# A change to a kernel

A Trainium2 kernel in raw Bass. Each change is traced through the code before it is run; then its result is given, and at the end why.

## The inputs

From the reference program:

~~~python
kernel_name = 'mk_recurrent_d1_jaxref_r2_0768df'
_drawn_inputs = setup_inputs
def setup_inputs(seed: int=0):
    np.random.seed(seed)
    _w = jnp.asarray
    def _L0_attn_setup():
        import jax, jax.numpy as jnp
        import numpy as np
        B, T, D, R = (8, 1024, 1024, 4)
        key = jax.random.key(seed)
        ks = jax.random.split(key, 9)
        u = jax.random.normal(ks[0], (B, T, D), dtype=jnp.float32)
        a = 3.0 + 0.2 * jax.random.uniform(ks[1], (D,), dtype=jnp.float32)
        b = 0.02 * jax.random.normal(ks[2], (D,), dtype=jnp.float32)
        c = 0.02 * jax.random.normal(ks[3], (D,), dtype=jnp.float32)
        d = 0.02 * jax.random.normal(ks[4], (D,), dtype=jnp.float32)
        gate_w = jax.random.normal(ks[5], (D, D), dtype=jnp.float32) / np.float32(np.sqrt(D))
        gate_b = jnp.zeros((D,), dtype=jnp.float32)
        d_lr_u = 0.02 * jax.random.normal(ks[6], (D, R), dtype=jnp.float32)
        d_lr_v = 0.02 * jax.random.normal(ks[7], (R, D), dtype=jnp.float32)
        return {'u': u, 'a': a, 'b': b, 'c': c, 'd': d, 'gate_w': gate_w, 'gate_b': gate_b, 'd_lr_u': d_lr_u, 'd_lr_v': d_lr_v}
    _L0_attn_in = _L0_attn_setup()
    def _L0_ffn_setup():
        import jax, jax.numpy as jnp
        import numpy as np
        TOP_K = 2
        key = jax.random.key(seed)
        ks = jax.random.split(key, 5)
        B, S, D, INTER, E = (4, 1024, 1024, 1024, 8)
        x = jax.random.normal(ks[0], (B, S, D), dtype=jnp.float32)
        w1 = jax.random.normal(ks[1], (INTER, D), dtype=jnp.float32) * (1.0 / np.sqrt(D))
        w3 = jax.random.normal(ks[2], (INTER, INTER), dtype=jnp.float32) * (1.0 / np.sqrt(INTER))
        w2 = jax.random.normal(ks[3], (D, INTER), dtype=jnp.float32) * (1.0 / np.sqrt(INTER))
        wr = jax.random.normal(ks[4], (E, D), dtype=jnp.float32) * (1.0 / np.sqrt(D))
        return {'x': x, 'w1': w1, 'w3': w3, 'w2': w2, 'wr': wr}
    _L0_ffn_in = _L0_ffn_setup()
    _d = {'L0_attn_u': _L0_attn_in['u'], 'L0_attn_a': _L0_attn_in['a'], 'L0_attn_b': _L0_attn_in['b'], 'L0_attn_c': _L0_attn_in['c'], 'L0_attn_d': _L0_attn_in['d'], 'L0_attn_gate_w': _L0_attn_in['gate_w'], 'L0_attn_gate_b': _L0_attn_in['gate_b'], 'L0_attn_d_lr_u': _L0_attn_in['d_lr_u'], 'L0_attn_d_lr_v': _L0_attn_in['d_lr_v'], 'L0_ffn_w1': _L0_ffn_in['w1'], 'L0_ffn_w3': _L0_ffn_in['w3'], 'L0_ffn_w2': _L0_ffn_in['w2'], 'L0_ffn_wr': _L0_ffn_in['wr']}
    _x0 = _d['L0_attn_u']
    _d['L0_attn_u'] = jax.random.normal(jax.random.fold_in(jax.random.key(seed), 1), (4, 1024, 1024), dtype=_x0.dtype)
    del _x0
    return _d
def setup_inputs(seed=0):
    import zlib
    import numpy as np
    out = dict(_drawn_inputs(seed))
    spreads = {'L0_attn_gate_b': (0.0, 0.8)}
    factors = {'L0_attn_a': 8.0,
     'L0_attn_b': 8.0,
     'L0_attn_c': 8.0,
     'L0_attn_gate_w': 4.385,
     'L0_attn_d_lr_u': 8.0,
     'L0_attn_d_lr_v': 8.0,
     'L0_ffn_w1': 7.842,
     'L0_ffn_w3': 2.955,
     'L0_ffn_wr': 8.0}
    for name, (base, spread) in spreads.items():
        noise = np.random.default_rng([zlib.crc32(name.encode()), seed]).standard_normal(out[name].shape)
        drawn = base * np.exp(spread * noise) if base else spread * noise
        out[name] = jnp.asarray(drawn.astype(out[name].dtype))
    for name, factor in factors.items():
        out[name] = (out[name] * factor).astype(out[name].dtype)
    return out
~~~

## The kernel

This version passes the check below.

~~~python
from contextlib import ExitStack
import concourse.bass as bass
from concourse import mybir
P = 128
D = 1024
KT = D // P
TOK = 4096
SEQ = 1024
CH = 512
NCH = TOK // CH
TPC = CH // P
E = 8
RANK = 4
EPS = 1e-5
SLOTS = 3
F32 = mybir.dt.float32
F32R = mybir.dt.float32r
U32 = mybir.dt.uint32
ALU = mybir.AluOpType
ACT = mybir.ActivationFunctionType
AX = mybir.AxisListType
CA, CB, CC, CD, CG, CU, CV, CW, CN = 0, 8, 16, 24, 32, 40, 72, 104, 168
class Waiter:
    def __init__(self, eng):
        self.eng = eng
        self.seen = {}
    def __call__(self, sem, value):
        if value > self.seen.get(id(sem), 0):
            self.seen[id(sem)] = value
            self.eng.wait_ge(sem, value)
def plan():
    visits = []
    for t in range(TPC):
        visits.append((t, "X", False))
    for t in range(TPC, 2 * TPC):
        visits.append((t, "H", False))
    for t in range(TPC, TOK // P):
        visits.append((t, "X", True))
    weights = [("g", q, h) for h in range(2) for q in range(KT // 2)]
    weights += [(m, k, 0) for m in ("w1", "w3", "w2") for k in range(KT)]
    groups, steps = [], []
    second = []
    def mm(*g):
        groups.append(g)
        steps.append(("MM", len(groups) - 1))
        if g[0] == "L2":
            second.append(len(groups) - 1)
    def s(*a):
        steps.append(a)
    s("XA", 0)
    for v in range(TPC):
        if v + 1 < TPC:
            s("XA", v + 1)
        s("XB", v)
        s("XT", v)
    for w in range(KT // 2):
        s("W", w)
    for e in range(KT):
        if e < KT // 2:
            s("W", KT // 2 + e)
        if e == 2:
            s("XA", TPC)
        if 3 <= e < 7:
            s("XB", TPC + e - 3)
            if e < 6:
                s("XA", TPC + e - 2)
        mm("G", 0, e)
        if 3 <= e < 7:
            s("XT", TPC + e - 3)
    for e in range(KT):
        s("W", KT + e)
        mm("G", 1, e)
    for c in range(NCH):
        nxt = 2 * TPC + c * TPC
        for f in range(KT):
            if f == KT - 1 and c + 1 < NCH:
                s("XA", nxt)
            mm("L1", c, f)
            if c == 0:
                s("W", 2 * KT + f)
                if f < 4:
                    s(f"AT{f}", 0)
            if f == 0 and c > 0:
                s("PH", 8 * c - 1)
            if f == 4:
                s("LG", c)
            if f == 5:
                s("RA", c)
            if f == 6:
                s("RB", c)
        if c + 1 < NCH:
            for j in range(TPC):
                s("XB", nxt + j)
                if j + 1 < TPC:
                    s("XA", nxt + j + 1)
                for h in range(2):
                    mm("L2", c, j, h)
                    if j + h > 0:
                        s("PH", 8 * c + 2 * j + h - 1)
                    if h == 0:
                        s("XT", nxt + j)
            continue
        for n in range(2 * TPC):
            mm("L2", c, n % TPC, n // TPC)
            s("W", 3 * KT + n)
            if n > 0:
                s("PH", 8 * c + n - 1)
            if n in (2, 3):
                s("Y8", n - 2)
            if n == TPC + 1:
                s("FT", 0)
    s("FM", 0)
    s("PH", 8 * NCH - 1)
    s("FT", 1)
    s("FM", 1)
    return visits, weights, groups, second, steps
def program(nc, x, gwT, w1T, w3T, w2T, small, out):
    visits, weights, groups, second, steps = plan()
    gat = {g: n for n, g in enumerate(groups)}
    items = [(s[0], s[1]) for s in steps if s[0] in ("XA", "W")]
    ring_of = {it: n for n, it in enumerate(items)}
    w_dram = {"g": gwT, "w1": w1T, "w3": w3T, "w2": w2T}
    t_need = [2 * TPC] + [2 * TPC * (c + 2) for c in range(1, NCH)]
    with ExitStack() as ctx:
        def sb(name, shape, dt=F32):
            return ctx.enter_context(nc.sbuf_tensor(name, shape, dt))
        def sem(name):
            return ctx.enter_context(nc.semaphore(name))
        W1h, W1l = sb("W1h", [P, KT, D], F32R), sb("W1l", [P, KT, D], F32R)
        W3h, W3l = sb("W3h", [P, KT, D], F32R), sb("W3l", [P, KT, D], F32R)
        Xh, Xl = sb("Xh", [P, KT, CH], F32R), sb("Xl", [P, KT, CH], F32R)
        Hh, Hl = sb("Hh", [P, KT, CH], F32R), sb("Hl", [P, KT, CH], F32R)
        ring = sb("ring", [P, SLOTS, D])
        xn = sb("xn", [P, D])
        tmp = sb("tmp", [P, 2, CH])
        h2h, h2l = sb("h2h", [P, CH], F32R), sb("h2l", [P, CH], F32R)
        lg16 = sb("lg16", [16, CH])
        cst = sb("cst", [P, CN])
        ident = sb("ident", [P, P])
        ones = sb("ones", [P, P])
        two = sb("two", [16, E])
        iota = sb("iota", [P, E])
        wrr = sb("wrr", [P, KT, 2 * E], F32R)
        st = sb("st", [P, 2, 12])
        mv = sb("mv", [P, 2, 2])
        ve = sb("ve", [P, 2])
        rs = sb("rs", [P, 2])
        mhalf = sb("mhalf", [P, 1])
        L = sb("L", [P, TPC, E])
        m8 = sb("m8", [P, TPC, E])
        ix = sb("ix", [P, TPC, E], U32)
        ixf = sb("ixf", [P, TPC, 2])
        dl = sb("dl", [P, TPC])
        th = sb("th", [P, TPC])
        g12 = sb("g12", [P, 2, TPC])
        Pa = sb("Pa", [P, TPC, E])
        Pb = sb("Pb", [P, TPC, E])
        Pr = sb("Pr", [P, TPC, 2 * E], F32R)
        hb = sb("hb", [P, KT])
        aa = sb("aa", [P, KT])
        us = sb("us", [P, 2, KT])
        um = sb("um", [P, KT])
        pr = sb("pr", [P, KT, RANK])
        prs = sb("prs", [P, RANK])
        rr = sb("rr", [P, RANK])
        de = sb("de", [P, KT])
        ug8 = sb("ug8", [P, KT, E])
        Gt = sb("Gt", [P, KT, E])
        Gi = sb("Gi", [P, KT, E])
        y = sb("y", [P, KT, E])
        oh, ol = wrr[:, :, 0:E], wrr[:, :, E:2 * E]
        main = [ctx.enter_context(nc.psum_tensor(f"main{i}", [P, CH], F32)) for i in range(3)]
        tb = [ctx.enter_context(nc.psum_tensor(f"tb{i}", [P, CH], F32)) for i in range(2)]
        lgp = ctx.enter_context(nc.psum_tensor("lgp", [P, CH], F32))
        acc = [ctx.enter_context(nc.psum_tensor(f"acc{i}", [P, CH], F32)) for i in range(2)]
        s_ld = [sem(f"s_ld{i}") for i in range(SLOTS)]
        s_st = [sem(f"s_st{i}") for i in range(SLOTS)]
        s_cp = sem("s_cp")
        s_cst = sem("s_cst")
        s_id = sem("s_id")
        s_po = sem("s_po")
        s_hb = sem("s_hb")
        s_wrh = sem("s_wrh")
        s_wr = sem("s_wr")
        s_dv = sem("s_dv")
        s_mv = sem("s_mv")
        s_rs = sem("s_rs")
        s_xn = sem("s_xn")
        s_T = sem("s_T")
        s_thi = sem("s_thi")
        s_tlo = sem("s_tlo")
        s_whi = sem("s_whi")
        s_wlo = sem("s_wlo")
        s_mm = sem("s_mm")
        s_ev = sem("s_ev")
        s_lo = sem("s_lo")
        s_ph = sem("s_ph")
        s_lg = sem("s_lg")
        s_lge = sem("s_lge")
        s_lgt = sem("s_lgt")
        s_lgc = sem("s_lgc")
        s_dl = sem("s_dl")
        s_th = sem("s_th")
        s_p = sem("s_p")
        s_um = sem("s_um")
        s_ra = sem("s_ra")
        s_att = sem("s_att")
        s_y = sem("s_y")
        s_yt = sem("s_yt")
        s_ye = sem("s_ye")
        s_x8 = sem("s_x8")
        s_f = sem("s_f")
        s_fa = sem("s_fa")
        s_fv = sem("s_fv")
        s_out = sem("s_out")
        NI, NV, NW = len(items), len(visits), len(weights)
        slot_of = [n % SLOTS for n in range(NI)]
        x8_slot, fin_slot = NI % SLOTS, (NI + 1) % SLOTS
        x8 = ring[0:E, x8_slot, :]
        fin = ring[0:E, fin_slot, :]
        y8 = xn[0:E, :]
        fps = [main[(len(groups) + 1 + h) % 3] for h in range(2)]
        def lgo(i):
            return lgp[:, 4 * i * E:4 * (i + 1) * E].rearrange("p (k e) -> p k e", e=E)
        def loaded(wait, it):
            n = ring_of[it]
            wait(s_ld[n % SLOTS], 16 * (n // SLOTS + 1))
        def dest(v):
            t, where, _ = visits[v]
            hi, lo = (Xh, Xl) if where == "X" else (Hh, Hl)
            return hi, lo, (t % TPC) * P
        def w_cut(w):
            m, k, h = weights[w]
            if m == "g":
                return slice(2 * k, 2 * k + 2), slice(h * CH, (h + 1) * CH)
            return slice(k, k + 1), slice(0, D)
        def w_src(w):
            ks, cs = w_cut(w)
            return w_dram[weights[w][0]].rearrange("(k p) n -> p k n", p=P)[:, ks, cs]
        def w_ring(w):
            ks, _ = w_cut(w)
            return ring[:, slot_of[ring_of[("W", w)]], :].rearrange("p (k n) -> p k n", k=ks.stop - ks.start)
        def w_dst(w):
            ks, cs = w_cut(w)
            hi, lo = (W1h, W1l) if weights[w][0] in ("w1", "w2") else (W3h, W3l)
            return hi[:, ks, cs], lo[:, ks, cs]
        def gate_x(c):
            return (Xh, Xl) if c == 0 else (Hh, Hl)
        block = ctx.enter_context(nc.Block())
        @block.sync
        def _(eng):
            wait = Waiter(eng)
            stored = [0] * SLOTS
            def store(n):
                kind, i = items[n]
                if kind != "XA" or not visits[i][2]:
                    return
                t = visits[i][0]
                loaded(wait, items[n])
                eng.dma_start(out[t * P:(t + 1) * P, :], ring[:, slot_of[n], :]).then_inc(s_st[slot_of[n]], 16)
                stored[slot_of[n]] += 16
            def free(n):
                if n < SLOTS:
                    return
                kind, i = items[n - SLOTS] if n - SLOTS < NI else (None, 0)
                if kind == "XA":
                    wait(s_xn, i + 1)
                    if stored[n % SLOTS]:
                        wait(s_st[n % SLOTS], stored[n % SLOTS])
                elif kind == "W":
                    wait(s_wlo, i + 1)
            for n in range(NI):
                free(n)
                kind, i = items[n]
                if kind == "XA":
                    t = visits[i][0]
                    dst, src = ring[:, slot_of[n], :], x[t * P:(t + 1) * P, :]
                else:
                    dst, src = w_ring(i), w_src(i)
                eng.dma_start(dst, src).then_inc(s_ld[slot_of[n]], 16)
                if n >= 1:
                    store(n - 1)
                if (kind, i) == ("W", 2 * KT - 1):
                    eng.dma_start(out[E:CH, :], x[E:CH, :]).then_inc(s_cp, 16)
            store(NI - 1)
            free(NI)
            eng.dma_start(x8, x[0:E, :]).then_inc(s_x8, 16)
            for h in range(2):
                wait(s_f, 3 + h)
                eng.dma_start(out[0:E, h * CH:(h + 1) * CH], fin[:, h * CH:(h + 1) * CH]).then_inc(s_out, 16)
            wait(s_cp, 16)
            for q in range(SLOTS):
                wait(s_st[q], stored[q])
            wait(s_out, 32)
        @block.gpsimd
        def _(eng):
            wait = Waiter(eng)
            eng.memset(ident[:, :], 0.0).then_inc(s_po, 1)
            eng.memset(ones[:, :], 1.0).then_inc(s_id, 1)
            eng.memset(two[:, :], 0.0).then_inc(s_po, 1)
            eng.memset(mhalf[:, :], -0.5).then_inc(s_po, 1)
            wait(s_po, 2)
            eng.affine_select(out=ident[:, :], in_=ident[:, :], compare_op=ALU.not_equal, fill=1.0,
                              base=0, pattern=[[-1, P]], channel_multiplier=1).then_inc(s_id, 1)
            eng.affine_select(out=two[:, :], in_=two[:, :], compare_op=ALU.not_equal, fill=1.0,
                              base=0, pattern=[[-1, E]], channel_multiplier=1).then_inc(s_po, 1)
            wait(s_po, 4)
            eng.affine_select(out=two[:, :], in_=two[:, :], compare_op=ALU.not_equal, fill=1.0,
                              base=-E, pattern=[[-1, E]], channel_multiplier=1).then_inc(s_id, 1)
            eng.iota(iota[:, :], pattern=[[1, E]], base=0, channel_multiplier=0,
                     allow_small_or_imprecise_dtypes=True).then_inc(s_id, 1)
            n = 4
            for v in range(NV):
                b = v % 2
                wait(s_mv, v + 1)
                eng.tensor_scalar(ve[:, b:b + 1], mv[:, b, 1:2], EPS, None, ALU.add).then_inc(s_po, 1)
                n += 1
                wait(s_po, n)
                eng.tensor_tensor(rs[:, b:b + 1], ve[:, b:b + 1], mhalf[:, :], ALU.pow).then_inc(s_rs, 1)
        @block.scalar
        def _(eng):
            wait = Waiter(eng)
            eng.dma_start(cst[:, :], small).then_inc(s_cst, 16)
            wait(s_cst, 16)
            eng.activation(hb[:, :], cst[:, CG:CG + KT], ACT.Copy, scale=0.5).then_inc(s_hb, 1)
            eng.activation(aa[:, :], cst[:, CA:CA + KT], ACT.Tanh).then_inc(s_hb, 1)
            eng.activation(wrr[:, :, 0:E], cst[:, CW:CW + KT * E].rearrange("p (k e) -> p k e", e=E),
                           ACT.Copy).then_inc(s_wrh, 1)
            for kind, i in steps:
                if kind == "W":
                    m = weights[i][0]
                    loaded(wait, (kind, i))
                    if m == "w3":
                        wait(s_mm, gat[("G", 1, KT - 1)] + 1)
                    if m == "w2":
                        wait(s_mm, gat[("L1", NCH - 1, KT - 1)] + 1)
                    eng.activation(w_dst(i)[0], w_ring(i), ACT.Copy).then_inc(s_whi, 1)
                elif kind == "XT":
                    hi, lo, t0 = dest(i)
                    for h in range(2):
                        wait(s_T, 2 * i + h + 1)
                        eng.activation(hi[:, 4 * h:4 * h + 4, t0:t0 + P],
                                       tb[h][:, :].rearrange("p (k t) -> p k t", t=P), ACT.Copy).then_inc(s_thi, 1)
                elif kind == "MM":
                    g = groups[i]
                    wait(s_mm, i + 1)
                    if i >= 2:
                        wait(s_lo, i - 1)
                    ps = main[i % 3][:, :]
                    if g[0] == "G":
                        e = g[2]
                        wait(s_hb, 1)
                        eng.activation(tmp[:, i % 2, :], ps, ACT.Tanh, bias=hb[:, e:e + 1], scale=0.5).then_inc(s_ev, 1)
                        continue
                    eng.activation(tmp[:, i % 2, :], ps, ACT.Silu)
                    if g[0] == "L1":
                        hi = Hh[:, g[2], :]
                    else:
                        hi = h2h[:, :]
                        wait(s_ph, second.index(i))
                    eng.activation(hi, ps, ACT.Silu).then_inc(s_ev, 1)
                elif kind == "LG":
                    wait(s_lg, i + 1)
                    eng.activation(lg16[:, :], lgp[0:16, :], ACT.Copy).then_inc(s_lge, 1)
                elif kind == "RB":
                    wait(s_dl, i + 1)
                    eng.activation(th[:, :], dl[:, :], ACT.Tanh, scale=0.5).then_inc(s_th, 1)
                elif kind == "Y8":
                    wait(s_yt, i + 1)
                    eng.activation(y8[:, i * CH:(i + 1) * CH], lgp[0:E, :], ACT.Copy).then_inc(s_ye, 1)
                elif kind == "FT":
                    wait(s_f, i + 1)
                    eng.activation(oh[:, 4 * i:4 * i + 4, :], lgo(i), ACT.Copy).then_inc(s_fa, 1)
                elif kind == "FM" and i == 1:
                    for h in range(2):
                        wait(s_mm, len(groups) + h + 1)
                        eng.activation(tmp[0:E, h, :], fps[h][0:E, :], ACT.Silu).then_inc(s_fa, 1)
        @block.tensor
        def _(eng):
            wait = Waiter(eng)
            wait(s_id, 4)
            def three(ps, sh, sl, mh, ml, first, last):
                eng.matmul(ps, sh, mh, start=first, stop=False)
                eng.matmul(ps, sh, ml, start=False, stop=False)
                return eng.matmul(ps, sl, mh, start=False, stop=last)
            for kind, i in steps:
                if kind == "XT":
                    wait(s_xn, i + 1)
                    for h in range(2):
                        if i >= 1:
                            wait(s_tlo, 2 * i + h - 1)
                        for q in range(4):
                            k = 4 * h + q
                            mm = eng.transpose(tb[h][:, q * P:(q + 1) * P], xn[:, k * P:(k + 1) * P], ident[:, :])
                        mm.then_inc(s_T, 1)
                elif kind == "MM":
                    g = groups[i]
                    ps = main[i % 3][:, :]
                    if i >= 3:
                        wait(s_ev, i - 2)
                    if g[0] == "G":
                        wait(s_tlo, 2 * TPC * (g[1] + 1))
                    elif g[0] == "L1":
                        wait(s_tlo, t_need[g[1]])
                    for k in range(KT):
                        first, last = k == 0, k == KT - 1
                        if g[0] == "G":
                            mh, ml = gate_x(g[1])
                            e = g[2]
                            wait(s_wlo, (e // (KT // 2)) * (KT // 2) + k // 2 + 1)
                            mm = three(ps, W3h[:, k, e * P:(e + 1) * P], W3l[:, k, e * P:(e + 1) * P],
                                       mh[:, k, :], ml[:, k, :], first, last)
                        elif g[0] == "L1":
                            f = g[2]
                            wait(s_wlo, KT + k + 1)
                            mm = three(ps, W1h[:, k, f * P:(f + 1) * P], W1l[:, k, f * P:(f + 1) * P],
                                       Xh[:, k, :], Xl[:, k, :], first, last)
                        else:
                            c, j, h = g[1:]
                            wait(s_wlo, 2 * KT + k + 1)
                            wait(s_lo, gat[("L1", c, k)] + 1)
                            mm = three(ps, Hh[:, k, j * P:(j + 1) * P], Hl[:, k, j * P:(j + 1) * P],
                                       W3h[:, k, h * CH:(h + 1) * CH], W3l[:, k, h * CH:(h + 1) * CH], first, last)
                    mm.then_inc(s_mm, 1)
                elif kind == "PH":
                    c, j, h = groups[second[i]][1:]
                    wait(s_p, c + 1)
                    wait(s_lo, second[i] + 1)
                    eng.matmul(acc[h][0:16, :], Pr[:, j, :], h2h[:, :], start=(c + j == 0), stop=False)
                    eng.matmul(acc[h][0:16, :], Pr[:, j, :], h2l[:, :], start=False,
                               stop=(c == NCH - 1 and j == TPC - 1)).then_inc(s_ph, 1)
                elif kind == "AT1":
                    wait(s_um, 1)
                    eng.matmul(lgp[:, 0:RANK], ones[:, :], prs[:, :], start=True, stop=True).then_inc(s_ra, 1)
                elif kind == "LG":
                    wait(s_wr, 1)
                    wait(s_att, 1)
                    if i >= 1:
                        wait(s_lgc, i)
                    for k in range(KT):
                        eng.matmul(lgp[0:16, :], wrr[:, k, :], Xh[:, k, :], start=(k == 0), stop=False)
                        mm = eng.matmul(lgp[0:16, :], wrr[:, k, :], Xl[:, k, :], start=False, stop=(k == KT - 1))
                    mm.then_inc(s_lg, 1)
                elif kind == "RA":
                    wait(s_lge, i + 1)
                    for j in range(TPC):
                        mm = eng.matmul(lgp[:, j * E:(j + 1) * E], lg16[:, j * P:(j + 1) * P], two[:, :],
                                        start=True, stop=True)
                    mm.then_inc(s_lgt, 1)
                elif kind == "Y8":
                    wait(s_y, 1)
                    wait(s_lgc, NCH)
                    if i:
                        wait(s_ye, i)
                    for q in range(4):
                        mm = eng.matmul(lgp[0:E, q * P:(q + 1) * P], y[:, 4 * i + q, :], ident[:, :],
                                        start=True, stop=True)
                    mm.then_inc(s_yt, 1)
                elif kind == "FT":
                    wait(s_fv, 2 * i + 1)
                    wait(s_ye, 2)
                    for k in range(4 * i, 4 * i + 4):
                        mm = eng.matmul(lgp[:, k * E:(k + 1) * E], lg16[:, (k % 4) * P:(k % 4 + 1) * P], two[:, :],
                                        start=True, stop=True)
                    mm.then_inc(s_f, 1)
                elif kind == "FM":
                    wait(s_ev, len(groups) - 1)
                    wait(s_wlo, NW)
                    wait(s_fv, 2 * i + 2)
                    for h in range(2):
                        cols = slice(h * CH, (h + 1) * CH)
                        for k in range(4 * i, 4 * i + 4):
                            mm = three(fps[h][0:E, :], oh[:, k, :], ol[:, k, :], W1h[:, k, cols], W1l[:, k, cols],
                                       k == 0, k == KT - 1)
                        if i == 1:
                            mm.then_inc(s_mm, 1)
        @block.vector
        def _(eng):
            wait = Waiter(eng)
            count = [0]
            def link(ins):
                count[0] += 1
                ins.then_inc(s_dv, 1)
                wait(s_dv, count[0])
            def tt(o, a, b, op):
                return eng.tensor_tensor(o, a, b, op)
            wait(s_wrh, 1)
            tt(wrr[:, :, E:2 * E], cst[:, CW:CW + KT * E].rearrange("p (k e) -> p k e", e=E),
               wrr[:, :, 0:E].bitcast(F32), ALU.subtract).then_inc(s_wr, 1)
            def attention():
                wait(s_ra, 1)
                link(eng.tensor_copy(rr[:, :], lgp[:, 0:RANK]))
                dv = cst[:, CV:CV + KT * RANK].rearrange("p (k r) -> p k r", r=RANK)
                link(tt(pr[:, :, :], dv, rr[:, :].unsqueeze(1).to_broadcast([P, KT, RANK]), ALU.mult))
                link(eng.tensor_reduce(de[:, :], pr[:, :, :], AX.X, ALU.add))
                link(eng.scalar_tensor_tensor(de[:, :], de[:, :], 1.0 / max(1.0, float(RANK)), cst[:, CD:CD + KT],
                                              ALU.mult, ALU.add))
                wait(s_hb, 2)
                link(eng.tensor_copy(Gt[:, :, 0], aa[:, :]))
                for t in range(1, E):
                    link(tt(Gt[:, :, t], Gt[:, :, t - 1], aa[:, :], ALU.mult))
                link(eng.tensor_copy(Gi[:, :, :], Gt[:, :, :]))
                link(eng.tensor_scalar(Gi[:, :, 0], Gt[:, :, 0], 1e-6, None, ALU.max))
                link(eng.reciprocal(Gi[:, :, :], Gi[:, :, :]))
                def col(c0):
                    return cst[:, c0:c0 + KT].unsqueeze(2).to_broadcast([P, KT, E])
                link(tt(y[:, :, :], ug8[:, :, :], col(CB), ALU.mult))
                link(tt(y[:, :, :], y[:, :, :], Gi[:, :, :], ALU.mult))
                for t in range(1, E):
                    link(tt(y[:, :, t], y[:, :, t], y[:, :, t - 1], ALU.add))
                link(tt(y[:, :, :], y[:, :, :], Gt[:, :, :], ALU.mult))
                link(tt(y[:, :, :], y[:, :, :], col(CC), ALU.mult))
                link(tt(ug8[:, :, :], ug8[:, :, :], de[:, :].unsqueeze(2).to_broadcast([P, KT, E]), ALU.mult))
                tt(y[:, :, :], y[:, :, :], ug8[:, :, :], ALU.add).then_inc(s_y, 1)
            for kind, i in steps:
                if kind == "XA":
                    b = i % 2
                    src = ring[:, slot_of[ring_of[(kind, i)]], :]
                    loaded(wait, (kind, i))
                    eng.bn_stats(st[:, b, 0:6], src[:, 0:CH])
                    link(eng.bn_stats(st[:, b, 6:12], src[:, CH:D]))
                    eng.bn_aggr(mv[:, b, :], st[:, b, :]).then_inc(s_mv, 1)
                elif kind == "XB":
                    b = i % 2
                    wait(s_rs, i + 1)
                    if i:
                        wait(s_T, 2 * i)
                    eng.tensor_scalar(xn[:, :], ring[:, slot_of[ring_of[("XA", i)]], :], mv[:, b, 0:1], rs[:, b:b + 1],
                                      ALU.subtract, ALU.mult).then_inc(s_xn, 1)
                elif kind == "XT":
                    hi, lo, t0 = dest(i)
                    for h in range(2):
                        wait(s_thi, 2 * i + h + 1)
                        tt(lo[:, 4 * h:4 * h + 4, t0:t0 + P], tb[h][:, :].rearrange("p (k t) -> p k t", t=P),
                           hi[:, 4 * h:4 * h + 4, t0:t0 + P].bitcast(F32), ALU.subtract).then_inc(s_tlo, 1)
                elif kind == "W":
                    wait(s_whi, i + 1)
                    hi, lo = w_dst(i)
                    tt(lo, w_ring(i), hi.bitcast(F32), ALU.subtract).then_inc(s_wlo, 1)
                elif kind == "MM":
                    g = groups[i]
                    if g[0] == "G":
                        c, e = g[1:]
                        hi, lo = gate_x(c)
                        wait(s_tlo, 2 * TPC * (c + 1))
                        link(tt(lgp[:, :], hi[:, e, :].bitcast(F32), lo[:, e, :].bitcast(F32), ALU.add))
                        wait(s_ev, i + 1)
                        ins = eng.scalar_tensor_tensor(lgp[:, :], tmp[:, i % 2, :], 1.0, lgp[:, :], ALU.add, ALU.mult,
                                                       accum_out=us[:, c, e:e + 1])
                        ins.then_inc(s_lo, 1)
                        wait(s_lo, i + 1)
                        if c == 0:
                            link(eng.tensor_scalar(ug8[:, e, :], lgp[:, 0:E], 0.5, None, ALU.mult))
                        continue
                    wait(s_ev, i + 1)
                    hi, lo = (Hh[:, g[2], :], Hl[:, g[2], :]) if g[0] == "L1" else (h2h[:, :], h2l[:, :])
                    tt(lo, tmp[:, i % 2, :], hi.bitcast(F32), ALU.subtract).then_inc(s_lo, 1)
                elif kind == "AT0":
                    link(tt(um[:, :], us[:, 0, :], us[:, 1, :], ALU.add))
                    link(eng.tensor_scalar(um[:, :], um[:, :], 0.5 / SEQ, None, ALU.mult))
                    du = cst[:, CU:CU + KT * RANK].rearrange("p (k r) -> p k r", r=RANK)
                    link(tt(pr[:, :, :], du, um[:, :].unsqueeze(2).to_broadcast([P, KT, RANK]), ALU.mult))
                    eng.tensor_reduce(prs[:, :], pr[:, :, :].rearrange("p k r -> p r k"), AX.X, ALU.add).then_inc(s_um, 1)
                elif kind == "AT2":
                    attention()
                    tt(um[:, :], um[:, :], um[:, :], ALU.mult).then_inc(s_att, 1)
                elif kind == "RA":
                    wait(s_lgt, i + 1)
                    eng.tensor_copy(L[:, :, :], lgp[:, 0:TPC * E].rearrange("p (j e) -> p j e", e=E)).then_inc(s_lgc, 1)
                    wait(s_lgc, i + 1)
                    for j in range(TPC):
                        ins = eng.max(m8[:, j, :], L[:, j, :])
                    link(ins)
                    for j in range(TPC):
                        eng.max_index(ix[:, j, :], m8[:, j, :], L[:, j, :])
                    tt(dl[:, :], m8[:, :, 0], m8[:, :, 1], ALU.subtract).then_inc(s_dl, 1)
                    wait(s_dl, i + 1)
                    link(eng.tensor_copy(ixf[:, :, :], ix[:, :, 0:2]))
                elif kind == "RB":
                    wait(s_th, i + 1)
                    eng.tensor_scalar(g12[:, 0, :], th[:, :], 0.5, 0.5, ALU.mult, ALU.add)
                    link(eng.tensor_scalar(g12[:, 1, :], th[:, :], -0.5, 0.5, ALU.mult, ALU.add))
                    for j in range(TPC):
                        for r, o in ((0, Pa), (1, Pb)):
                            ins = eng.tensor_scalar(o[:, j, :], iota[:, :], ixf[:, j, r:r + 1], g12[:, r, j:j + 1],
                                                    ALU.is_equal, ALU.mult)
                    link(ins)
                    link(tt(Pa[:, :, :], Pa[:, :, :], Pb[:, :, :], ALU.add))
                    link(eng.tensor_copy(Pr[:, :, 0:E], Pa[:, :, :]))
                    tt(Pr[:, :, E:2 * E], Pa[:, :, :], Pr[:, :, 0:E].bitcast(F32), ALU.subtract).then_inc(s_p, 1)
                elif kind == "FT":
                    wait(s_ph, 8 * NCH - (TPC if i == 0 else 0))
                    eng.tensor_copy(lg16[:, :], acc[i][0:16, :]).then_inc(s_fv, 1)
                    wait(s_fa, i + 1)
                    tt(ol[:, 4 * i:4 * i + 4, :], lgo(i), oh[:, 4 * i:4 * i + 4, :].bitcast(F32),
                       ALU.subtract).then_inc(s_fv, 1)
                elif kind == "FM" and i == 1:
                    wait(s_x8, 16)
                    for h in range(2):
                        cols = slice(h * CH, (h + 1) * CH)
                        wait(s_fa, 3 + h)
                        link(tt(fin[:, cols], tmp[0:E, h, :], y8[:, cols], ALU.mult))
                        tt(fin[:, cols], fin[:, cols], x8[:, cols], ALU.add).then_inc(s_f, 1)
def kernel(**inputs):
    import numpy as np
    import concourse.bacc as bacc
    from concourse.bass_utils import run_bass_kernel_spmd
    nc = bacc.Bacc("TRN2", target_bir_lowering=False, num_devices=1, dynamic_dma_scratch_size=1024)
    t = {k: np.asarray(v) for k, v in inputs.items()}
    def rows(v):
        return np.ascontiguousarray(v.reshape(KT, P, -1).transpose(1, 0, 2).reshape(P, -1))
    small = np.concatenate(
        [rows(t["L0_attn_" + n]) for n in ("a", "b", "c", "d", "gate_b", "d_lr_u")]
        + [rows(t["L0_attn_d_lr_v"].T), rows(t["L0_ffn_wr"].T)], axis=1)
    arrays = {
        "x": np.ascontiguousarray(t["L0_attn_u"].reshape(TOK, D)),
        "gwT": np.ascontiguousarray(t["L0_attn_gate_w"].T),
        "w1T": np.ascontiguousarray(t["L0_ffn_w1"].T),
        "w3T": np.ascontiguousarray(t["L0_ffn_w3"].T),
        "w2T": np.ascontiguousarray(t["L0_ffn_w2"].T),
        "small": np.ascontiguousarray(small),
    }
    args = [nc.dram_tensor(n, a.shape, mybir.dt.from_np(a.dtype), kind="ExternalInput").ap() for n, a in arrays.items()]
    out = nc.dram_tensor("out", (TOK, D), F32, kind="ExternalOutput").ap()
    program(nc, *args, out)
    r = run_bass_kernel_spmd(nc, [arrays], core_ids=[0])
    return r.results[0]["out"].reshape(t["L0_attn_u"].shape)
~~~

## The check

Each version is built for the chip and then run in the instruction-level simulator with its race detector on. The run must end, and the outputs must be finite and agree with the reference within bounds. A version can fail by a data race, a semaphore race, a deadlock, NaN or inf, wrong values, a read of memory that it has not written, or a refusal by the build. The simulator fills memory that was never written with NaN and refuses most reads of bytes that still belong to an earlier tile.

## Change 1, to the kernel above

~~~diff
--- before.py
+++ after.py
@@ -48,11 +48,13 @@
     def s(*a):
         steps.append(a)
     s("XA", 0)
-    for v in range(TPC):
+    for v in range(TPC + 1):
         if v + 1 < TPC:
             s("XA", v + 1)
-        s("XB", v)
-        s("XT", v)
+        if v < TPC:
+            s("XB", v)
+        if v >= 1:
+            s("XT", v - 1)
     for w in range(KT // 2):
         s("W", w)
     for e in range(KT):
@@ -101,8 +103,10 @@
                         s("XT", nxt + j)
             continue
         for n in range(2 * TPC):
+            s("W", 3 * KT + n)
+            if n == TPC + 1:
+                s("FA", 0)
             mm("L2", c, n % TPC, n // TPC)
-            s("W", 3 * KT + n)
             if n > 0:
                 s("PH", 8 * c + n - 1)
             if n in (2, 3):
@@ -111,6 +115,7 @@
                 s("FT", 0)
     s("FM", 0)
     s("PH", 8 * NCH - 1)
+    s("FA", 1)
     s("FT", 1)
     s("FM", 1)
     return visits, weights, groups, second, steps
@@ -229,6 +234,10 @@
             t, where, _ = visits[v]
             hi, lo = (Xh, Xl) if where == "X" else (Hh, Hl)
             return hi, lo, (t % TPC) * P
+        def xbuf(v):
+            return tmp[:, :, :].rearrange("p a n -> p (a n)") if v in (1, 3) else xn[:, :]
+        def xbuf_before(v):
+            return 2 * (v - 1) if v < TPC else 2 * v
         def w_cut(w):
             m, k, h = weights[w]
             if m == "g":
@@ -391,7 +400,7 @@
                             wait(s_tlo, 2 * i + h - 1)
                         for q in range(4):
                             k = 4 * h + q
-                            mm = eng.transpose(tb[h][:, q * P:(q + 1) * P], xn[:, k * P:(k + 1) * P], ident[:, :])
+                            mm = eng.transpose(tb[h][:, q * P:(q + 1) * P], xbuf(i)[:, k * P:(k + 1) * P], ident[:, :])
                         mm.then_inc(s_T, 1)
                 elif kind == "MM":
                     g = groups[i]
@@ -523,9 +532,9 @@
                 elif kind == "XB":
                     b = i % 2
                     wait(s_rs, i + 1)
-                    if i:
-                        wait(s_T, 2 * i)
-                    eng.tensor_scalar(xn[:, :], ring[:, slot_of[ring_of[("XA", i)]], :], mv[:, b, 0:1], rs[:, b:b + 1],
+                    if i >= 2:
+                        wait(s_T, xbuf_before(i))
+                    eng.tensor_scalar(xbuf(i), ring[:, slot_of[ring_of[("XA", i)]], :], mv[:, b, 0:1], rs[:, b:b + 1],
                                       ALU.subtract, ALU.mult).then_inc(s_xn, 1)
                 elif kind == "XT":
                     hi, lo, t0 = dest(i)
@@ -588,9 +597,10 @@
                     link(tt(Pa[:, :, :], Pa[:, :, :], Pb[:, :, :], ALU.add))
                     link(eng.tensor_copy(Pr[:, :, 0:E], Pa[:, :, :]))
                     tt(Pr[:, :, E:2 * E], Pa[:, :, :], Pr[:, :, 0:E].bitcast(F32), ALU.subtract).then_inc(s_p, 1)
-                elif kind == "FT":
+                elif kind == "FA":
                     wait(s_ph, 8 * NCH - (TPC if i == 0 else 0))
                     eng.tensor_copy(lg16[:, :], acc[i][0:16, :]).then_inc(s_fv, 1)
+                elif kind == "FT":
                     wait(s_fa, i + 1)
                     tt(ol[:, 4 * i:4 * i + 4, :], lgo(i), oh[:, 4 * i:4 * i + 4, :].bitcast(F32),
                        ALU.subtract).then_inc(s_fv, 1)
~~~

### Trace

1. The hunks in order.
 - `plan`, prologue: `range(TPC + 1)`, with XT delayed one trip behind XB.
 - `plan`, last chunk: `s("W", 3 * KT + n)` moves ahead of `mm("L2", ...)`, and a new `s("FA", 0)` stands before the mm of n = 5.
 - `plan`, tail: `s("FA", 1)` before `FT 1`.
 - New helpers `xbuf` (visits 1 and 3 use `tmp`, the others `xn`) and `xbuf_before` (a value of s_T).
 - Tensor XT reads `xbuf(i)`. Vector XB writes `xbuf(i)` and waits on s_T from i = 2.
 - Vector: the `lg16` copy out of `acc[i]`, with its wait on s_ph, moves from FT to FA.

2. Prologue order by hand: XA0; XA1, XB0; XA2, XB1, XT0; XA3, XB2, XT1; XB3, XT2; XT3. The ring order XA0..XA3, W0.. is unchanged. XA3 reuses slot 0 after `wait(s_xn, 1)`, which XB0 raises before the vector queue reaches XA3.

3. Is a buffer rewritten before its transpose has read it? XB2 writes xn after s_T 2, so both halves of visit 0 are done. XB3 writes tmp after s_T 4, so visit 1 is done. XB4 waits for 8, and XB35 for 70. XB0 and XB1 are first writes. The flattened tmp is 2 x 512 = 1024 contiguous fp32, so slices `k * P` up to 1024 fit, and PE may read SBUF.

4. Can the prologue block? PE XT1 waits for s_tlo 1 and 2, from vector XT0, which precedes XB2. XB3 wants s_T 4, from PE XT1, whose data XB1 wrote. PE XT2 wants s_tlo 3 and 4, from vector XT1, before XB3. PE XT3 wants 5 and 6, from vector XT2. No cycle forms.

5. XB0 is now followed by XA2 without XT0's waits between, and visits 0 and 2 both use index 0 of mv and rs. Does XA2's `bn_aggr` overwrite mv[:, 0] under XB0's read? Before it stands `link(eng.bn_stats(...))`. Its s_dv wait covers a vector instruction issued after XB0 on the same in-order queue, the argument that already covers the unlinked first `bn_stats`. Pool's rewrite of rs[:, 0] waits for s_mv 3, raised by that `bn_aggr`. Pool's earlier read of mv[:, 0] ended before s_rs 1, which XB0 waited for. This place holds.

6. When does tmp return to its old use? Scalar's first Tanh into tmp[:, 0] waits for s_mm 1. Group 0 on PE is issued after the visit 3 transposes and after `wait(s_tlo, 8)`, which needs s_T 8. The read of tmp is over by then.

7. FA0: s_ph 60 comes from PH 59, issued by PE in trip n = 4. PH 59 needs s_lo of trip n = 3, which vector has already passed, so FA0 does not block. PH 56..59 complete h = 0, so acc[0] is final, while the later PHs write acc[1], another bank. lg16's earlier PE reads ended at s_lgt 8, which vector waited for in RA. s_fv still counts FA0 = 1, FT0 = 2, FA1 = 3, FT1 = 4, matching `2 * i + 1` and `2 * i + 2`. FA1 overwrites lg16 after vector's FT0 waited for s_fa 1, which follows PE's FT0 reads. Scalar and PE have no FA branch, and need none.

8. The moved W: scalar w2 copies wait for `s_mm` of the last L1 group, so W1 is no longer read. Ring loads W24..W26 need the slots of XA33..XA35, freed in chunk 6, and W27 needs s_wlo 25. Nothing there depends on a later L2 trip, so the move makes no deadlock.

9. What did the old place of W imply for those who wait on it? The only PE wait on the w2 parts is in FM:
`wait(s_ev, len(groups) - 1)`, `wait(s_wlo, NW)`, `wait(s_fv, 2 * i + 2)`.
Groups: 16 G + 64 L1 + 64 L2 = 144. `fps[h]` is main[(145 + h) % 3], so fps[0] = main[1] and fps[1] = main[2]. Group 142 used main[1]. Group 143, the last L2, used main[143 % 3] = main[2].

10. s_ev goes up once per group, so `wait(s_ev, 143)` covers groups 0..142 only. It frees main[1]. Does anything hold main[2] until scalar has read group 143? Before the change, vector's steps were MM 143, then W31. MM 143 on vector has `wait(s_ev, 144)`, so the s_wlo increment to 32 came after scalar's second Silu of group 143. `wait(s_wlo, NW)` therefore supplied the missing order.

11. After the change W31 stands before MM 143 on both queues. Scalar copies W31 after s_mm of the last L1 group and before it touches group 143. Vector then waits for s_whi 32, subtracts and raises s_wlo to 32, with no wait for s_ev 144. At that point vector has passed only group 142's s_ev 143.

12. Do other waits on PE before FM0 close it? PE's last steps are MM 143, PH 62, FM0. PH 62 waits for `s_lo` at second[62] + 1 = 143, so group 142. FM0's s_fv 2 comes from vector's FT0 in trip n = 5. PH 63, which would wait for s_lo 144, comes after FM0 in the plan. None covers group 143.

13. The two sides then: scalar in MM 143 runs `eng.activation(tmp[:, i % 2, :], ps, ACT.Silu)` after s_mm 144, waits for s_ph 63, and runs the second Silu from main[2]. PE raises s_ph 63 at PH 62 and goes straight to FM0. There h = 0 issues 12 matmuls into main[1], and then h = 1 writes `fps[1][0:E, :]` = main[2], partitions 0..7, with start at k == 0. Nothing orders that write after either Silu. The Trainium skill, on PSUM, says that a TensorE write and a ScalarE access in one bank and quadrant at once are a collision, which hardware neither stalls nor arbitrates. If the write came early, it would also damage group 143's rows.

14. Could the 12 matmuls count as an order? They only delay; no semaphore links scalar's read to PE's write. A detector working from semaphores sees two unordered accesses, whatever the timing.

15. Weighing: the prologue and FA hold (steps 3 to 7). The fault is the lost implication s_wlo 32 → s_ev 144, which leaves PE's FM0 write to main[2] unordered with scalar's reads of group 143. Wrong values are only a possible consequence on some timings; the missing order is there on every schedule. The forecast is a data race in PSUM on main[2].

Verdict before the run: it fails with a data race (chance of passing: 4 in 100).

### Result

The version failed with a data race.

~~~text
PsumBankConflict: PSUM bank conflict (core 0): Activation READ(main2) and the earlier PE WRITE(main2) both use PSUM bank 2, partitions 0-31, and nothing orders them: the earlier instruction is PE instruction #4061 and engine Activation is only synchronized with PE instructions through #4041.
Prior Instruction I-5809 :  PE Matmult out=[dt.float32@main2_set:[[512, 8], [1, 512]]] in=[dt.float32r@W1h_set+1536:[[8192, 128], [1, 512]], dt.float32r@wrr_set+24:[[128, 128], [1, 8]]] start_tensor_calc=False stop_tensor_calc=False tile_size=(128, 32) tile_position=(0, 0) 
Current Instruction I-1312 : ACT Activation wait:S[s_lo]>=142 out=[dt.float32@tmp_set+512:[[1024, 128], [1, 512]]] in=[dt.float32@main2_set:[[512, 128], [1, 512]], 0, 1, 0] func=ActivationFunctionType.Silu 
  Fi
~~~

## Trying a fix

Steps 9 to 13 found this fault. PE I-5809 writes `main2` from `W1h_set+1536` and `wrr_set+24`: FM0, h = 1, k = 1, third product. ACT I-1312, with s_lo 142 and `tmp_set+512`, is group 143's first Silu. FM must wait for s_ev 144.

~~~diff
--- before.py
+++ after.py
@@ -474,5 +474,5 @@
                     mm.then_inc(s_f, 1)
                 elif kind == "FM":
-                    wait(s_ev, len(groups) - 1)
+                    wait(s_ev, len(groups))
                     wait(s_wlo, NW)
                     wait(s_fv, 2 * i + 2)
~~~

Scalar raises s_ev 144 with the second Silu of group 143, after both reads of `main[2]`, so FM0 can no longer overlap them. The new risk is a deadlock: that Silu needs s_mm 144, s_lo 142 and s_ph 63. PE raises the first and last before FM0, and PH 62 already waits for s_lo 143. PH 63 is not needed. The moved W and FA steps stay; a second fault hidden behind the first remains a small risk. Chance of passing: 94 in 100.

The patched version passed the check.

The pass confirms that `wait(s_ev, len(groups))` orders both reads of group 143 before FM0 and blocks nothing; the patched version was not run on a chip. The patch cures the fault and keeps the whole change. It gives up the overlap of the 12 matmuls into main[1] with scalar's work on group 143. `wait(s_ev, len(groups) - 1 + h)` inside the h loop would be another place.

## Why change 1 failed

The deciding rule, from the message and the Trainium skill's page on PSUM, is that two engines on one bank and quadrant need an order. Before the change, vector's W 31 stood behind MM 143's `wait(s_ev, 144)`, so FM's `wait(s_wlo, NW)` carried that order. By that page a chip neither stalls nor arbitrates on overlap: it raises an error notification, and the colliding reads mostly get wrong data. Whether the streams would overlap there is not run.

The trace in hindsight. Steps 9 to 12 decided it, and step 13 followed the write to main[2] as the message reports it. Recounted: 144 groups, fps on main[1] and main[2], s_ph 60 and 63, 36 visits, 12 matmuls for h = 0.

The pass of the patched version, which keeps the moved W, the delayed XT, `xbuf` and FA, agrees with steps 3 to 8 in the simulator. No step rested on left-out lines. Damage to group 143's rows, in step 13, was offered only as possible and stays not run.

To carry over. When a semaphore increment is moved earlier in an engine's program, list every wait on it and ask which earlier waits of that engine it had been passing on. Here a weight semaphore had silently guarded the reuse of a PSUM bank that `wait(s_ev, len(groups) - 1)` left uncovered.
